# Conditioned top-2 mixture of experts with three-layer MLP experts

A Trainium2 kernel in Tile, and a series of changes to it. Each change is traced through the code, then its result is given.

The kernel gates 4096 tokens, ranks them per expert, and gathers their rows by indirect DMA into tiles of `BT = 128` tokens; after the first `F` tiles, up to `SLOTS = 4` tiles of one expert form a unit. For units of several tiles, `Fast` computes layers one and two as seven block products in PSUM banks taken from `PB`, with ScalarE copying partial sums and VectorE combining them into `hid[0]` and `hid[1]`. Layer three runs through `layer3`, `Wide` or `Duo`, and each finished tile is scaled and sent by an indirect DMA that adds into the output rows, except the last one sent, which is written plainly. Weights stream through the rings `w1r`, `w2r` and `w3r`, and the tail is traced once per entry of `ARMS` under `tc.Switch`. Instructions are issued in program order under `tc.manual_schedule()`; the framework derives the semaphores from tile accesses, and `add_manual_dep` and `declare_no_dep` adjust some edges, mostly those of the scatters.

## The inputs

The reference program's inputs, by name, type and shape:

~~~text
x: float32 [64, 64, 256]
cond_256: float32 [64, 64]
L0_cond_rms_w: float32 [256]
L0_cond_wg_W: float32 [256, 8]
L0_cond_wg_b: float32 [8]
L0_cond_gg_W: float32 [64, 8]
L0_cond_gg_b: float32 [8]
L0_cond_W1: float32 [8, 256, 512]
L0_cond_b1: float32 [8, 512]
L0_cond_W2: float32 [8, 512, 512]
L0_cond_b2: float32 [8, 512]
L0_cond_W3: float32 [8, 512, 256]
L0_cond_b3: float32 [8, 256]
~~~

## The kernel

This version passes the check below. Parts that the changes do not touch are left out, as marked.

~~~python
from contextlib import ExitStack
import numpy as np
import concourse.bass as bass
import concourse.tile as tile
from concourse import mybir
from concourse.bass import ts
from concourse.masks import make_identity
from concourse._compat import with_exitstack
F32 = mybir.dt.float32
F16 = mybir.dt.float16
I32 = mybir.dt.int32
AF = mybir.ActivationFunctionType
ALU = mybir.AluOpType
AX = mybir.AxisListType
EPS = 1e-6
BIG = 3.0e38
CU = 4
SHAPES = [
    (5, 6, (125, 120, 117, 112, 96, 88, 77, 68)),
    (5, 5, (127, 124, 123, 116, 113, 108, 95, 86)),
    (6, 3, (128, 126, 121, 119, 116, 109, 96, 93)),
    (7, 4, (118, 96, 94, 91, 87, 79, 74, 70)),
# ... lines 23 to 63 left out
):
    nc = tc.nc
    V = nc.vector
    P = 128
    B, S, H = x.shape
    G = cond.shape[1]
    E, _, M = W1.shape
    NT = B * S
    NI = NT // P
    TPB = 4
    NG = NI // TPB
    HC = H // P
    MC = M // P
    REP = P // B
    TOPK = 2
    NA = 8
    GA = NA // TPB
    NB = NI - NA
    BT = 128
    SQ = 32
    NPAIR = NT * TOPK
    F = E - 1
    NREST = (NPAIR - max(0, TOPK - E + F) * BT + E * (BT - 1)) // BT
    NSURE = (NPAIR - F * BT) // BT
    NQ = (NSURE - 3 * E) // 4
    NP = (NSURE - E - 4 * NQ) // 2
    KN = 3
    NQT = min(q for q, _, _ in SHAPES)
    NS = len(SHAPES)
    RING, RING2 = 3, 4
    SLOTS = 4
    FULL, HALF, ONE = SLOTS * BT // CU, 2 * BT // CU, BT // CU
    M2, HB = M // 2, MC // 2
    GC = 16
    NCH = TOPK * NI // GC
# ... lines 99 to 104 left out
    const = ctx.enter_context(tc.tile_pool(name="const", bufs=1))
    wall = ctx.enter_context(tc.tile_pool(name="wall", bufs=1))
    psum = ctx.enter_context(tc.tile_pool(name="psum", bufs=1, space=bass.MemoryType.PSUM))
    PB = [psum.tile([P, 512], F32, tag=f"pb{k}", name=f"pb{k}") for k in range(8)]
    def buf(pool, shape, name, dt=F32):
        return pool.tile(shape, dt, tag=name, name=name)
    rings = {}
    def ring(pool, shape, tag, bufs, b, dt=F32):
        if tag not in rings:
            rings[tag] = [buf(pool, shape, f"{tag}_{k}", dt) for k in range(bufs)]
        return rings[tag][b % bufs]
    rwT = const.tile([P, HC], F32, name="rwT")
    wg_in = const.tile([P, HC, E], F32, name="wg_in")
    cond_sb = const.tile([B, G], F32, name="cond_sb")
    gg_sb = const.tile([G + 2, E], F32, name="gg_sb")
    vecs = const.tile([2 * E * MC, P], F32, name="vecs")
    b3_sb = const.tile([P, E, H], F32, name="b3_sb")
    w1r = [wall.tile([P, HC, M], F32, name=f"w1r{k}") for k in range(RING)]
    w2r = [wall.tile([P, MC, M], F32, name=f"w2r{k}") for k in range(RING2)]
    w3r = [wall.tile([P, MC, H], F32, name=f"w3r{k}") for k in range(RING)]
    big = wall.tile([P, NG - GA, TPB, H], F32, name="big")
    bigf = big.rearrange("p j k h -> p (j k h)")
    hid = [wall.tile([P, MC, SLOTS * BT], F32, name=f"hid{k}") for k in range(2)]
    ident = const.tile([P, P], F32, name="ident")
# ... lines 129 to 132 left out
    ones = const.tile([P, P], F32, name="ones")
    V.memset(ones, 1.0)
    ones16 = const.tile([P, P], F16, name="ones16")
    V.memset(ones16, 1.0)
    tri = const.tile([P, P], F16, name="tri")
# ... lines 138 to 140 left out
    ntri = const.tile([P, P], F16, name="ntri")
# ... lines 142 to 145 left out
    fresh = const.tile([P, NB, E], F32, name="fresh")
    V.memset(fresh, 0.0)
    V.memset(fresh[:, :, 0:1], -BIG)
    iotx = const.tile([P, P, GC], F16, name="iotx")
    nc.gpsimd.iota(iotx, [[1, P], [0, GC]], base=0, channel_multiplier=0, allow_small_or_imprecise_dtypes=True)
    iot = const.tile([P, 1], F32, name="iot")
    nc.gpsimd.iota(iot, [[0, 1]], base=0, channel_multiplier=1, allow_small_or_imprecise_dtypes=True)
    KE = KN * E
    eidx = const.tile([P, E], F32, name="eidx")
    nc.gpsimd.iota(eidx, [[1, E]], base=0, channel_multiplier=0, allow_small_or_imprecise_dtypes=True)
    firsts = const.tile([P, E], F32, name="firsts")
    nc.gpsimd.memset(firsts, float(BT))
    nc.gpsimd.memset(firsts[:, F:E], 0.0)
    shp = const.tile([P, NS, E + 2], F32, name="shp")
    known = [
# ... lines 161 to 163 left out
    each = np.ascontiguousarray(np.broadcast_to(np.array(known, np.float32), (P, NS, E + 2)))
    nc.gpsimd.dma_start(shp, nc.inline_tensor(each, name="shapes").ap())
    whole = const.tile([P, GC, NREST], F16, name="whole")
    OFFA = NT // 2 - 4
    assert OFFA % NI >= NA
    toka = const.tile([P, NA], F32, name="toka")
    nc.gpsimd.iota(toka, [[1, NA]], base=-OFFA, channel_multiplier=NI, allow_small_or_imprecise_dtypes=True)
    both = const.tile([P, P // 2], F32, name="both")
    nc.gpsimd.tensor_tensor(both, ident[:, 0 : P // 2], ident[:, P // 2 : P], ALU.add)
    quad = const.tile([P, SQ], F32, name="quad")
    nc.gpsimd.tensor_tensor(quad, both[:, 0:SQ], both[:, SQ : 2 * SQ], ALU.add)
    idxA = const.tile([P, E], I32, name="idxA")
    idxR = const.tile([P, NREST], I32, name="idxR")
    ebt = const.tile([P, 1], I32, name="ebt")
    nex = const.tile([P, 1], I32, name="nex")
    shut = const.tile([P, 1], F32, name="shut")
    vT = const.tile([P, 2, E, MC], F32, name="vT")
    xin = [big[:, j % (NG - GA)] for j in range(NG)]
    def load_x(j, n=1):
# ... lines 183 to 186 left out
    gx = ctx.enter_context(tc.tile_pool(name="gx", bufs=1))
    def t2(name, n, dt=F32):
        return buf(gx, [P, n], name, dt)
    def t3(name, n):
        return buf(gx, [P, n, E], name)
    def te(name, dt=F32):
        return buf(gx, [P, E], name, dt)
# ... lines 194 to 203 left out
    TB = [PB[k] for k in (0, 1, 2, 5, 4)]
    def squares(i, eng):
# ... lines 206 to 208 left out
        else:
            V.tensor_tensor_reduce(sqs[eng], xi, xi, 1.0, 0.0, ALU.mult, ALU.add, ss[:, i : i + 1])
    def turn(j, c, n, eng, bank):
        turn_pe(j, c, bank)
        turn_copy(n, eng, bank)
    def turn_pe(j, c, bank, ks=range(TPB)):
        for k in ks:
            nc.tensor.transpose(TB[bank][:, ts(k, P)], xin[j][:, k, ts(c, P)], ident)
    def turned(n):
        return hid[1 - n // 4][:, n % 4] if n < 8 else (qs[0] + mixA[2:])[n - 8]
    def turn_copy(n, eng, bank):
        tp, xTc = TB[bank], turned(n)
        if eng == "V":
            V.tensor_copy(xTc, tp)
        else:
            nc.scalar.copy(xTc, tp)
# ... lines 225 to 233 left out
    HT = TPB * P // 2
    def gates_2(bufs, bank, order):
        for q, c in order:
            for h in range(2):
# ... lines 238 to 244 left out
                )
    def upright_2(dst):
        gtp = dst[:, 0:HT].rearrange("p (k r) -> p k r", k=2)
        for k in range(2):
            nc.tensor.transpose(gtp[:, k], gTs[:, ts(k, P)], ident)
        return gtp.rearrange("p k (q e) -> p q k e", q=4)[:, :, :, 0:E]
    def upright(bank):
        gtp = bank.rearrange("p (k r) -> p k r", k=TPB)
        for k in range(TPB):
# ... lines 254 to 264 left out
    def busy(n):
        one = nc.const_aps.tensor(1.0, [P, P], F32)
        for _ in range(n):
            nc.tensor.matmul(PB[3][:, 0:P], lhsT=one, rhs=one, start=True, stop=True)
        nc.tensor.matmul(PB[3][:, 0 : P // 2], lhsT=one, rhs=one[:, 0 : P // 2], start=True, stop=True)
    class Part:
# ... lines 271 to 288 left out
        def over_e(self, t):
            return t.unsqueeze(2).to_broadcast([P, self.n, E])
        def over_i(self, t):
            return t.unsqueeze(1).to_broadcast([P, self.n, E])
        def along(self, t):
            return t.unsqueeze(2).to_broadcast([P, E, self.n])
# ... lines 295 to 354 left out
        def totals(self):
            at = self.inc[:, 0 : 1 + E * self.n : self.n]
            nc.tensor.matmul(self.tot, lhsT=ones16, rhs=at, start=True, stop=True)
        def pick(self, dst):
            self.pick_all()
            self.pick_sum(dst)
        def pick_all(self):
            V.tensor_tensor(self.pre, self.slot.unsqueeze(1).to_broadcast([P, TOPK, E, self.n]), self.ohe, ALU.mult)
        def pick_sum(self, dst):
            with nc.allow_low_precision(reason="one term of the sum is not 0, and ranks are exact"):
                V.tensor_reduce(dst, self.pre.rearrange("p k e i -> p k i e"), AX.X, ALU.add)
        def exps(self):
            nc.scalar.activation(self.w, self.w, AF.Exp)
            nc.scalar.activation(self.t["d2"], self.t["d2"], AF.Exp)
# ... lines 369 to 373 left out
        def first_of(self, eng):
            eng.tensor_tensor(
                self.cw8, self.ohe[:, 0].rearrange("p e i -> p i e"), self.over_e(self.t["den"]), ALU.mult
            )
        def spread(self, cwd, cw8, i0, eng=nc.gpsimd, queue=nc.gpsimd):
            eng.tensor_tensor(self.w, self.ohe[:, 1].rearrange("p e i -> p i e"), self.over_e(self.t["d2"]), ALU.mult)
            eng.tensor_tensor(self.cw8, self.cw8, self.w, ALU.add)
# ... lines 381 to 387 left out
    def load_weights(e, parts=(0, 1, 2)):
        for k in parts:
            dst, src = (
                (w1r[e % RING], W1[e].rearrange("(p c) m -> p c m", c=HC)),
                (w2r[e % RING2], W2[e].rearrange("(c p) n -> p c n", p=P)),
                (w3r[e % RING], W3[e].rearrange("(c p) h -> p c h", p=P)),
            )[k]
            loads.append(nc.sync.dma_start(dst, src))
    squares_late = []
    left = [NA + i for i in (0, 1, 4, 5, 2, 3, 6, 7)] + list(range(NA + 8, NI))
    def some(n):
        for _ in range(n):
            squares(left.pop(0), "V")
    def first_part():
# ... lines 402 to 409 left out
            load_x(j)
        nc.scalar.sqrt(warm, ones[:, 0:E])
        V.memset(epsb, H * EPS)
        V.memset(wg_sb, 0.0)
        V.memset(condT[G : G + 2, :, :], 1.0)
        V.memset(cw8B, 0.0)
        for k in range(3):
            V.memset(ring(run, [P, H], "xg", 3, k), 0.0)
        V.memset(cgR, 0.0)
        busy(8)
        rwp, cps, gps = PB[7][:, P : P + HC], PB[7][0:G, 2 * P : 2 * P + B], PB[7][:, 3 * P : 3 * P + E]
        for i in (2, 3):
            squares(i, "A")
        for i in (0, 1):
# ... lines 424 to 426 left out
        squares(TPB + 2, "A")
        nc.tensor.transpose(rwp, rw2, ident[:HC, :HC])
        V.tensor_copy(rwT, rwp)
        V.scalar_tensor_tensor(
            wg_sb[:, :, 0:E], wg_in, float(H) ** 0.5, rwT.unsqueeze(2).to_broadcast([P, HC, E]), ALU.mult, ALU.mult
        )
        squares(TPB, "V")
# ... lines 434 to 481 left out
        pA.pick(lo16A.rearrange("p (k i) -> p k i", k=TOPK))
        tabA = PB[7][:, 0:E]
        GH = GC // 4
        for g0 in range(0, GC, GH):
            hs = slice(g0, g0 + GH)
            V.tensor_tensor(
                ohA[:, :, hs], iotx[:, :, hs], lo16A[:, hs].unsqueeze(1).to_broadcast([P, P, GH]), ALU.is_equal
            )
            for g in range(g0, g0 + GH):
                nc.tensor.matmul(tabA, lhsT=ohA[:, :, g], rhs=mvA[:, g, :], start=(g == 0), stop=(g == GC - 1))
            if g0 + GH < GC:
                turn_pe(j0, 0, 3, [g0 // GH])
        pA.totals()
        turn_pe(j0, 0, 3, [TPB - 1])
        turn_copy(8, "A", 3)
        V.tensor_scalar(sa[:, 0:E], tabA, 0.0, float(NT), ALU.is_equal, ALU.mult)
        V.scalar_tensor_tensor(idxA, tabA, float(OFFA), sa[:, 0:E], ALU.add, ALU.add)
        V.tensor_copy(totA1, pA.tot)
        some(3)
    def other_loads():
        sent = nc.gpsimd.memset(shut, 0.0)
        load_weights(1, (0,))
        tc.add_manual_dep(
            loads[2].ins,
            sent.ins.name,
            mybir.DependencyInfo(mybir.DependencyClass.Sync, mybir.DependencyReason.DATA),
            reason="the first tile's rows are asked for first",
        )
        load_weights(0, (2,))
        load_weights(1, (1,))
        load_weights(2, (0,))
        nc.sync.dma_start(b3_sb[:, 0:2], b3[0:2].unsqueeze(0).to_broadcast([P, 2, H]))
        load_weights(1, (2,))
        load_weights(2, (1,))
# ... lines 516 to 539 left out
    def third_part():
        nc.scalar.copy(gTs[:, 0:HT], PB[7][:, 0:HT])
        some(len(left))
# ... lines 543 to 553 left out
    def rest():
# ... lines 555 to 578 left out
        def down(t):
            return t.unsqueeze(2).to_broadcast([P, E, E])
# ... lines 581 to 671 left out
        LW, HW = P * GC // 2, NREST * GC // 2
        homes = (0, HW + 3 * (LW + HW))
        assert homes[1] + HW <= NG * TPB * H - GA * TPB * H
        def cols(c):
            return slice(c * GC, (c + 1) * GC)
        def high_at(c):
            h0 = homes[c % 2]
            return bigf[:, h0 : h0 + HW].bitcast(F16).rearrange("p (g t) -> p g t", g=GC)
        def across(c):
            return hi16[:, cols(c)].unsqueeze(2).to_broadcast([P, GC, NREST])
# ... lines 682 to 724 left out
    def ranks_of_rest():
        pB.ranks()
        pB.totals()
    run = ctx.enter_context(tc.tile_pool(name="run", bufs=1))
# ... lines 729 to 742 left out
    ARMS = list(shapes())
    plan = ARMS[0][0:NQT]
    def width(u):
        return BT if u < F else CU * plan[u - F][1]
    def size(u):
        return (width(u) + BT - 1) // BT
    def paired(u):
        return size(u) > 1
    def tiles(u):
        b = u if u < F else F + plan[u - F][0]
        return list(range(b, b + size(u)))
    def turn_of(u, k):
        return (u if u < F else F + sum(size(v) for v in range(F, u))) + k
    def within(u, k):
        return slice(k * BT, min(k * BT + BT, width(u)))
    def slots(u):
        n = size(u)
        s0 = 0 if n > 2 else u * n % SLOTS
        return slice(s0, s0 + n)
    def index(b):
        return idxA[:, b : b + 1] if b < F else idxR[:, b - F : b - F + 1]
    def fetch(dst, src, b):
        return nc.gpsimd.indirect_dma_start(
            out=dst,
# ... lines 767 to 778 left out
    def gather(b):
        fetches.append(fetch(ring(run, [P, H], "xg", 3, b), xrows, b))
    def gather_unit(u):
        for k, b in enumerate(tiles(u)):
            fetches.append(fetch(xgR[(u - F) % 2][:, k], xrows, b))
    NCG = 16
# ... lines 785 to 792 left out
    def passing(u):
        return scr[u % 3][0 : len(tiles(u)) * P // SQ]
    def stow(u):
        nc.sync.dma_start(
            passing(u).rearrange("q r f -> r q f"),
            xgR[(u - F) % 2][:, 0 : size(u)].rearrange("r s (g f) -> r (s g) f", g=P // SQ),
        )
# ... lines 800 to 827 left out
    def arena(t, sizes):
        views, at = [], 0
        for n in sizes:
            views.append(t[:, at : at + n])
            at += n
        return views
    SW1, SW2, ST1, ST2 = HC // 2 * M2, HB * M2, HC // 2 * SLOTS // 2 * BT, HB * SLOTS // 2 * BT
    iotf = iotx.rearrange("p r g -> p (r g)").bitcast(F32)
    hotf = ohA.rearrange("p r g -> p (r g)").bitcast(F32)
    *s2, qa, qb, qc = arena(bigf, [SW2] * 4 + [ST2] * 3)
    s2 = [t.rearrange("p (c m) -> p c m", c=HB) for t in s2]
    s1 = [t.rearrange("p (c m) -> p c m", c=HC // 2) for t in arena(iotf, [SW1] * 4)]
    mixA = arena(hotf, [ST2] * 2) + arena(buf(run, [P, 2 * ST2], "mixB"), [ST2] * 2)
    mixX = arena(buf(run, [P, 4 * ST1], "mixX"), [ST1] * 4)
    qs = [arena(buf(run, [P, 3 * ST2], "q1s"), [ST2] * 3), [qa, qb, qc]]
    UEA = [[PB[0], PB[1], PB[2]], [PB[4], PB[7], PB[3]]]
    def expert(u, engine):
        b = tiles(u)[0]
        _, (e,) = nc.values_load_multi_w_load_instructions(
            ebt[b - F : b - F + 1, 0:1],
            engines=[engine],
            min_val=0,
            max_val=E - 1,
            skip_runtime_bounds_check_because="a count of E - 1 comparisons",
        )
        return bass.ds(e, 1)
    QUEUES = {mybir.EngineType.SP: nc.sync, mybir.EngineType.Activation: nc.scalar}
    def stream_1(u, engine=mybir.EngineType.Activation):
        e = expert(u, engine)
        QUEUES[engine].dma_start(w1r[u % RING], W1[e].rearrange("e (p c) m -> p (e c) m", c=HC))
    def stream_2(u, engine=mybir.EngineType.Activation):
        e = expert(u, engine)
        QUEUES[engine].dma_start(w2r[u % RING2], W2[e].rearrange("e (c p) n -> p (e c) n", p=P))
    def stream_3(u, engine=mybir.EngineType.Activation):
        e = expert(u, engine)
        QUEUES[engine].dma_start(w3r[u % RING], W3[e].rearrange("e (c p) h -> p (e c) h", p=P))
    def streams(u, end):
        if F < u + 2 < end:
            stream_1(u + 2)
        if F < u + 1 < end:
            stream_2(u + 1)
            stream_3(u + 1)
# ... lines 870 to 877 left out
    def scales(u):
        for k, b in enumerate(tiles(u)):
            cw = ring(run, [P, 1], "cw", 8, turn_of(u, k))
            V.tensor_copy(cw, cgs[b][:, ex[u]])
            cgs[b] = cw
    def scaled(u, eng="V"):
# ... lines 884 to 898 left out
        ww[u].append(cws)
    def scaled_onto(u, k, old):
        b = tiles(u)[k]
        cw = cgs.pop(b)
# ... lines 903 to 933 left out
    class Fast:
        def __init__(self, u, l):
# ... lines 936 to 941 left out
            self.t = [t[:, 0 : self.k * self.w].rearrange("p (c t) -> p c t", c=self.k) for t in mix]
        def tall(self, t):
            return t.rearrange("p (c t) -> p c t", c=HB)
        def src(self, i, j):
# ... lines 946 to 949 left out
            return xT[:, c].rearrange("p c s t -> p c (s t)")[:, :, i0 : i0 + self.w]
        def dst(self, i, j):
            return hid[self.l][:, i * HB : (i + 1) * HB, j * self.w : (j + 1) * self.w]
        def blocks(self):
# ... lines 954 to 959 left out
        def fold(self):
            a11, a12, a22, s1_, s2_, s3_, s4_ = self.blocks()
            if self.l:
                a21 = ww[self.u][2][:, 0:HB, M2:M]
            else:
                a21 = ww[self.u][0][:, 0 : HC // 2, M2:M]
            V.tensor_tensor(s1_, a21, a22, ALU.add)
            yield
            V.tensor_tensor(s2_, s1_, a11, ALU.subtract)
            yield
            V.tensor_tensor(s3_, a11, a21, ALU.subtract)
            yield
            V.tensor_tensor(s4_, a12, s2_, ALU.subtract)
            yield
# ... lines 974 to 983 left out
        def mix(self, k):
            t, b = self.t, self.src
            d, x, y = ((0, b(0, 1), b(0, 0)), (1, b(1, 1), t[0]), (2, b(1, 1), b(0, 1)), (3, b(1, 0), t[1]))[k - 1]
            V.tensor_tensor(t[d], x, y, ALU.subtract)
        def p(self, k):
            a11, a12, a22, s1_, s2_, s3_, s4_ = self.blocks()
            t, b = self.t, self.src
            bank, w, x, new = {
                1: (self.U, a11, b(0, 0), True),
                2: (self.A, a12, b(1, 0), not self.seeded),
                3: (self.X, s4_, b(1, 1), False),
                4: (self.U, a22, t[3], False),
                5: (self.X, s1_, t[0], True),
                6: (self.U, s2_, t[1], False),
                7: (self.U, s3_, t[2], False),
            }[k]
            for n in range(HB):
                for c in range(self.k):
                    nc.tensor.matmul(
                        bank[:, ts(n, self.w)],
                        lhsT=w[:, c, ts(n, P)],
                        rhs=x[:, c],
                        start=new and n == 0 and c == 0,
                        stop=n == HB - 1 and c == self.k - 1,
                        skip_group_check=True,
                    )
            if k == 1 and self.seeded:
                nc.scalar.copy(self.A, self.U)
            elif k in (1, 5, 6):
                nc.scalar.copy(self.q[(1, 6, 5).index(k)], self.tall(self.X if k == 5 else self.U))
        def c11(self):
            if self.seeded:
                for n in range(HB):
                    self.relu(n, self.dst(0, 0)[:, n], self.tall(self.A)[:, n])
                return
            V.tensor_tensor(self.dst(0, 0), self.tall(self.A), self.q[0], ALU.add)
        def c12(self):
            V.tensor_tensor(self.dst(0, 1), self.tall(self.X), self.q[1], ALU.add)
        def c22(self):
            V.tensor_tensor(self.dst(1, 1), self.tall(self.U), self.q[2], ALU.add)
        def p4_apart(self, bank):
            a22, out = self.blocks()[2], bank[:, 0 : HB * self.w]
            for n in range(HB):
                for c in range(self.k):
                    nc.tensor.matmul(
                        out[:, ts(n, self.w)],
                        lhsT=a22[:, c, ts(n, P)],
                        rhs=self.t[3][:, c],
                        start=n == 0 and c == 0,
                        stop=n == HB - 1 and c == self.k - 1,
                        skip_group_check=True,
                    )
            nc.scalar.copy(self.q[0], self.tall(out))
        def c21(self):
            V.tensor_tensor(self.dst(1, 0), self.tall(self.U), self.q[0], ALU.add)
        def r2(self):
            for n in range(HB):
                x = self.dst(1, 0)[:, n]
                self.relu(HB + n, x, x)
        def relu(self, n, out, src):
            nc.scalar.activation(out, src, AF.Relu, bias=ww[self.u][1][:, self.l, n : n + 1])
        def r1(self):
            for n in range(HB):
                x = hid[self.l][:, n, self.w * self.seeded : 2 * self.w]
                self.relu(n, x, x)
        def r22(self):
            for n in range(HB):
                x = self.dst(1, 1)[:, n]
                self.relu(HB + n, x, x)
        def r21(self):
            for n in range(HB):
                self.relu(HB + n, self.dst(1, 0)[:, n], self.tall(self.U)[:, n])
    ys = buf(run, [P, SLOTS, H], "ys")
    b3d = buf(run, [P, E, H // 2], "b3d")
    def b3_differences(es):
        V.tensor_tensor(b3d[:, es], b3_sb[:, es, H // 2 : H], b3_sb[:, es, 0 : H // 2], ALU.subtract)
    def y_of(u, k):
        if F - 2 <= u < F:
            return ring(run, [P, H], "xg", 3, u + 2)
        return ys[:, slots(u).start + k]
    class Wide:
# ... lines 1065 to 1075 left out
        def fold(self):
            (b11, b12), (b21, b22), t = *self.b, self.t
            V.tensor_tensor(t[0], b12, b11, ALU.subtract)
            V.tensor_tensor(t[1], b22, t[0], ALU.subtract)
            V.tensor_tensor(t[2], b22, b12, ALU.subtract)
            V.tensor_tensor(t[3], b21, t[1], ALU.subtract)
        def mix(self, k):
            (a11, a21), (a12, a22), s = *self.a, self.s
            x, y, op = {
                1: (a21, a22, ALU.add),
                2: (s[0], a11, ALU.subtract),
                3: (a11, a21, ALU.subtract),
                4: (a12, s[1], ALU.subtract),
            }[k]
            V.tensor_tensor(s[k - 1], x, y, op)
        def p(self, k):
            (a11, a21), (a12, a22), s = *self.a, self.s
            (b11, b12), (b21, b22), t = *self.b, self.t
            bank, a, b, new = {
                1: (self.U, a11, b11, True),
                2: (self.A, a12, b21, False),
                3: (self.X, s[3], b22, False),
                4: (self.U, a22, t[3], False),
                5: (self.X, s[0], t[0], True),
                6: (self.U, s[1], t[1], False),
                7: (self.U, s[2], t[2], False),
            }[k]
            for j in range(2):
                for c in range(HB):
                    nc.tensor.matmul(
                        bank[:, ts(j, H // 2)],
                        lhsT=a[:, c, ts(j, P)],
                        rhs=b[:, c],
                        start=new and j == 0 and c == 0,
                        stop=j == 1 and c == HB - 1,
                        skip_group_check=True,
                    )
            if k == 1:
                nc.scalar.copy(self.A, self.U)
            elif k in (5, 6):
                nc.scalar.copy(self.q[(6, 5).index(k)], self.X if k == 5 else self.U)
        def y(self, j, i):
            return ys[:, 2 * j : 2 * j + 2, ts(i, H // 2)]
        def c(self, j, i):
            bank, q = {(0, 0): (self.A, None), (0, 1): (self.X, 0), (1, 1): (self.U, 1), (1, 0): (self.U, None)}[j, i]
            src = bank.rearrange("p (k h) -> p k h", k=2)
            if q is None:
                nc.scalar.copy(self.y(j, i), src)
            else:
                V.tensor_tensor(self.y(j, i), src, self.q[q].rearrange("p (k h) -> p k h", k=2), ALU.add)
    class Duo(Wide):
        def __init__(self, u):
            super().__init__(u)
            self.a = [[hid[1][:, ts(i, HB), ts(j, BT)] for j in range(2)] for i in range(2)]
            self.s = [t[:, 0 : HB * BT].rearrange("p (c t) -> p c t", c=HB) for t in mixA]
            self.U, self.X, self.A = (PB[k][:, 0 : H // 2] for k in (5, 6, 3))
            self.q = [t[:, 0 : H // 2] for t in qs[1]]
            self.cw = [cgs.pop(b) for b in tiles(u)]
            self.last = PB[3][:, H : 2 * H]
            e = expert(u, mybir.EngineType.Activation)
            self.b3 = b3_sb[:, e].rearrange("p e h -> p (e h)")
            nc.scalar.copy(self.U, self.b3[:, 0 : H // 2])
            nc.scalar.copy(self.X, b3d[:, e].rearrange("p e h -> p (e h)"))
            if size(u) > 2:
                n = rows(u, 2)
                nc.scalar.copy(self.last[0:n], self.b3[0:n])
        def p(self, k):
            (a11, a21), (a12, a22), s = *self.a, self.s
            (b11, b12), (b21, b22), t = *self.b, self.t
            bank, a, b = {
                1: (self.U, a11, b11),
                2: (self.A, a12, b21),
                3: (self.X, s[3], b22),
                4: (self.U, a22, t[3]),
                5: (self.X, s[0], t[0]),
                6: (self.U, s[1], t[1]),
                7: (self.U, s[2], t[2]),
            }[k]
            for c in range(HB):
                nc.tensor.matmul(
                    bank, lhsT=a[:, c], rhs=b[:, c], start=False, stop=c == HB - 1, skip_group_check=True
                )
            if k == 1:
                nc.scalar.copy(self.A, self.U)
            elif k == 6:
                nc.scalar.mul(self.q[0], self.U, self.cw[0])
            elif k == 5:
                nc.scalar.mul(self.q[1], self.X, self.cw[1])
        def c(self, j, i):
            y = y_of(self.u, j)[:, ts(i, H // 2)]
            bank, q = {(0, 0): (self.A, None), (0, 1): (self.X, 0), (1, 1): (self.U, 1), (1, 0): (self.U, None)}[j, i]
            if q is None:
                nc.scalar.mul(y, bank, self.cw[j])
            else:
                V.scalar_tensor_tensor(y, bank, self.cw[j], self.q[q], ALU.mult, ALU.add)
        def third(self):
            cols, w3 = within(self.u, 2), ww[self.u][3]
            n = cols.stop - cols.start
            for c in range(MC):
                nc.tensor.matmul(
                    self.last[0:n],
                    lhsT=hid[1][:, c, cols],
                    rhs=w3[:, c, :],
                    start=False,
                    stop=c == MC - 1,
                    skip_group_check=True,
                )
        def third_out(self):
            n = rows(self.u, 2)
            nc.scalar.mul(y_of(self.u, 2)[0:n], self.last[0:n], self.cw[2][0:n])
        def send(self, k):
            send(self.u, tiles(self.u)[k], y_of(self.u, k), rows(self.u, k), False)
    def duo(u):
        return size(u - 1) == 3 and size(u) > 2
    def sums(u, k):
        bank, part = {1: (u % 2, 0), 4: (k // 2, k % 2)}.get(size(u), (k % 2, k // 2))
        return PB[5 + bank][:, ts(part, H)]
    def layer3(u, which=None, order=range(MC)):
        w3 = ww[u][3]
        for k in which or range(size(u)):
            for i, n in enumerate(order):
                cols = within(u, k)
                nc.tensor.matmul(
                    sums(u, k)[0 : cols.stop - cols.start], lhsT=hid[1][:, n, cols], rhs=w3[:, n, :], start=(i == 0), stop=(i == MC - 1)
                )
    def layer3_of(u, ns):
        w3 = ww[u][3]
        for n in ns:
            nc.tensor.matmul(
                sums(u, 0)[0:BT], lhsT=hid[1][:, n, 0:BT], rhs=w3[:, n, :], start=(n == 0), stop=(n == MC - 1)
            )
    def rows(u, k):
        cols = within(u, k)
        return cols.stop - cols.start
    def narrow(u, k):
        return size(u) == 3 and k == 2 and rows(u, k) <= SQ
    def parts_of(u, k):
        w3, n = ww[u][3], SQ
        cols, apart = slice(k * BT, k * BT + n), P // n
        for c in range(MC):
            q = c % apart
            nc.tensor.matmul(
                sums(u, k)[q * n : q * n + n],
                lhsT=hid[1][:, c, cols],
                rhs=w3[:, c, :],
                start=(c < apart),
                stop=(c >= MC - apart),
            )
        nc.scalar.copy(y_of(u, k), sums(u, k))
    def joined(u, k):
        nc.tensor.matmul(sums(u, k)[0:SQ], lhsT=quad, rhs=y_of(u, k), start=True, stop=True)
    def give(u, which=None, summed=False, written=False, held=None):
        bs, cws = tiles(u), ww[u][4]
        given.setdefault(u, 0)
        for k in which or range(size(u)):
            b = bs[k]
            cw, bc = cws[k]
            n = within(u, k).stop - k * BT
            y = y_of(u, k)
            src = y if summed else sums(u, k)
            V.scalar_tensor_tensor(y[0:n], src[0:n], cw[0:n], bc[0:n], ALU.mult, ALU.add)
            if held is None:
                send(u, b, y, n, written)
            else:
                held.append((u, b, y, n, written))
            given[u] += 1
        if given[u] == len(bs):
            ww.pop(u)
    def send(u, b, y, n, written):
        if u not in opened:
            opened[u] = True
            adds.append([])
        add = nc.gpsimd.indirect_dma_start(
            out=orows,
            out_offset=bass.IndirectOffsetOnAxis(ap=index(b)[0:n], axis=0),
            in_=y[0:n],
            in_offset=None,
            bounds_check=NT - 1,
            oob_is_err=False,
            **({} if written else {"compute_op": ALU.add}),
        )
        if reads and not written:
            tc.declare_no_dep(add.ins, reads[0].ins, reason="the tiles of a unit are of one expert: no token twice")
        if b < F:
            for f in fills[1:]:
                tc.declare_no_dep(add.ins, f.ins, reason="the first F tiles hold tokens of the first part alone")
        behind = list(adds[-2]) if len(adds) > 1 else [fills[0]]
        if b >= F and not behind_fills:
            behind += fills[1:]
            behind_fills.append(b)
        for a in adds[-1]:
            tc.declare_no_dep(add.ins, a.ins, reason="the tiles of a unit are of one expert: no token twice")
        for a in behind:
            tc.add_manual_dep(
                add.ins,
                a.ins.name,
                mybir.DependencyInfo(mybir.DependencyClass.Sync, mybir.DependencyReason.DATA),
                reason="a token's row is read and written back",
            )
        adds[-1].append(add)
    given = {}
    opened, held, first_folds = {}, [], []
    reads = []
    behind_fills = []
    NF = 4
    def head_step(u):
        if u + 3 < F:
            gather(u + 3)
        for k in range(3 * u, min(3 * u + 3, F)):
            gather_cw(k)
        layer1(u, {1: ranks_of_rest} if u == 2 else None)
        if u == 0:
# ... lines 1288 to 1290 left out
            load_weights(u + RING, (1,))
            nc.sync.dma_start(b3_sb[:, 2:4], b3[2:4].unsqueeze(0).to_broadcast([P, 2, H]))
            third_part()
            squares(squares_late.pop(), "A")
            layer2(u, {0: lambda: squares(squares_late.pop(), "A"), 1: last_upright, 2: lambda: transpose_x(1)})
            stage_1(1)
# ... lines 1297 to 1345 left out
        if u == F - 2:
            stream_1(F + 1, mybir.EngineType.SP)
            nc.sync.dma_start(b3_sb[:, 6:8], b3[6:8].unsqueeze(0).to_broadcast([P, 2, H]))
    def fill(k, queue=nc.scalar):
        i = NA + k * (NB // NF)
        f = queue.dma_start(our[:, i : i + NB // NF, :], xr[:, i : i + NB // NF, :])
        for a in sum(adds, []):
            tc.declare_no_dep(f.ins, a.ins, reason="the first F tiles hold tokens of the first part alone")
        fills.append(f)
    def fetches_of(u, last):
        far = F + 1 < u + 2 < last
        if far:
            gather_unit(u + 2)
            stow(u + 2)
        return far
    def step(u, last):
        far = fetches_of(u, last)
        if u == last:
            old = xgR[(u - F) % 2][:, 0]
            reads.append(fetch(old, orows, tiles(u - 1)[0]))
        if u < last:
            layer1(u)
            if u >= F:
                streams(u, last)
        if u + 1 < last:
            gather_cw(u + 1)
        while held:
            send(*held.pop(0))
        if u - 1 >= F:
            scales(u - 1)
        if u < last:
            scaled(u - 1)
        if u + 1 < last:
            stage_1(u + 1)
            if u + 1 > F:
                transpose_x(u + 1)
        folds = iter(())
        if u == F - 1:
            stow(F + 1)
            shuffle(F + 1)
            stream_2(F + 1, mybir.EngineType.SP)
            for _ in Fast(F, 0).fold():
                pass
            folds = first_folds.append(Fast(F, 1).fold()) or iter(())
            for _ in range(2):
                next(first_folds[0])
        if far:
            shuffle(u + 2)
        if u == last:
            ww[u - 1].append({})
            for k in reversed(range(size(u - 1))):
                scaled_onto(u - 1, k, None if k else old)
                layer3(u - 1, [k], (2, 3, 0, 1) if 2 * k * BT >= width(u - 1) else range(MC))
                give(u - 1, [k], written=k == 0)
            reads.clear()
            return
        layer3(u - 1)
        if u == F - 1:
            stream_1(F + 2, mybir.EngineType.SP)
            stream_3(F + 1, mybir.EngineType.SP)
        give(u - 1, held=held if u == F - 1 else None)
        for _ in folds:
            pass
    def step_fast(u, last):
# ... lines 1410 to 1437 left out
        if u == F:
# ... lines 1439 to 1441 left out
            f.mix(4)
            for _ in first_folds.pop():
                pass
            f.p(6)
# ... lines 1446 to 1449 left out
            f.c22()
            f.r22()
            g.mix(1)
            f.p4_apart(PB[3])
            fill(1)
            f.c21()
            f.r2()
            g.mix(2)
            give(u - 1)
            g.mix(3)
            b3_differences(slice(F - 1, E))
            stage_1(u + 1)
            g.mix(4)
            for _ in nf.fold():
                pass
        elif size(u - 1) == SLOTS:
            before, third = Fast(u - 1, 1), Wide(u - 1)
            scales(u - 1)
            if u == CUT - 1:
                streams(u, last)
            f.p(1)
            if u == F + 1:
                fill(2)
            before.c22()
            before.r22()
            for k in (1, 2, 3):
                g.sum_of(k)
# ... lines 1477 to 1526 left out
            if fast_next:
                for _ in nf.fold():
                    pass
            give(u - 1, (2, 3), True)
            g.mix(4)
        elif duo(u):
            before = Fast(u - 1, 1)
            scales(u - 1)
            f.p(1)
            before.c22()
            before.r22()
            before.p(3)
            f.p(5)
            before.c12()
            before.r1()
            pair = Duo(u - 1)
            pair.fold()
            before.p(4)
            before.r21()
            pair.mix(1)
            pair.mix(2)
            pair.mix(3)
            f.p(2)
            f.c11()
            f.p(6)
            pair.mix(4)
            pair.p(1)
            f.p(3)
            f.c12()
# ... lines 1556 to 1591 left out
        else:
# ... lines 1593 to 1612 left out
            streams(u, last)
            for _ in staged:
                pass
            first, then, last_ = {2: ([0], [1], []), 3: ([0], [1], [2]), 4: ([0, 1], [2], [3])}[n]
            layer3(u - 1, first)
            f.p(7)
            thin = [k for k in last_ if narrow(u - 1, k)]
            for k in thin:
                parts_of(u - 1, k)
            if n > 2:
                g.mix(1)
            f.c22()
            f.r22()
            if n == 2:
                g.mix(1)
# ... lines 1628 to 1633 left out
            give(u - 1, then)
            g.mix(2)
            g.mix(3)
            if fast_next:
                for _ in nf.fold():
                    pass
            for k in thin:
                joined(u - 1, k)
            if last_ and not thin:
                layer3(u - 1, last_)
            g.mix(4)
            if last_:
                give(u - 1, last_)
        if follows:
            transpose_x(u + 1)
        if far:
            shuffle(u + 2)
        if fast_next:
            for k in (1, 2, 3, 4):
                nf.mix(k)
        for k in (1, 5, 6, 2):
            g.p(k)
        g.c11()
        g.p(7)
        if not fast_next:
            g.c22()
            g.r22()
# ... lines 1661 to 1665 left out
    def steps(u0, u1, last):
        for u in range(u0, u1):
            if u < last and paired(u):
                step_fast(u, last)
            else:
                step(u, last)
                if u < last:
                    layer2(u)
            if u == last - 2:
                nc.gpsimd.drain()
    CUT = F + NQT - 2
    ENGS = (
# ... lines 1678 to 1683 left out
    EARLY = (mybir.EngineType.DVE, mybir.EngineType.Activation)
    with tc.manual_schedule():
# ... lines 1686 to 1695 left out
        def until(label):
            while label is not None and next(other) != label:
                pass
# ... lines 1699 to 1701 left out
        for u in range(F - 1, CUT):
            if u == CUT - 3:
                _, (arm,) = nc.values_load_multi_w_load_instructions(
                    nex[0:1, 0:1],
                    min_val=0,
                    max_val=len(ARMS) - 1,
                    skip_runtime_bounds_check_because="the number of a shape of the tail",
                )
            elif u >= CUT - 2:
                tc.switch_hint({e: arm for e in ENGS if (e in EARLY) == (u == CUT - 2)}, len(ARMS), "tail")
            steps(u, u + 1, F + NQT + 1)
    kept = (ww, ex, cgs, given, opened)
    state = [{k: list(v) if isinstance(v, list) else v for k, v in d.items()} for d in kept]
    done = [list(a) for a in adds]
    for k in tc.Switch(arm, len(ARMS), hint="tail"):
        for d, old in zip(kept, state):
            d.clear()
            d.update({b: list(v) if isinstance(v, list) else v for b, v in old.items()})
        adds[:] = [list(a) for a in done]
        plan[:] = ARMS[k]
        last = F + len(plan)
        with tc.manual_schedule():
            steps(CUT, last + 1, last)
_INS = [
# ... lines 1726 to 1728 left out
_OUTS = [((64, 64, 256), "float32")]
def kernel(**inputs):
# ... lines 1731 to 1737 left out
    for name in _INS:
        a = _np.ascontiguousarray(inputs[name])
        arrays[f"in_{name}_dram"] = a
        args.append(nc.dram_tensor(f"in_{name}_dram", a.shape, _mybir.dt.from_np(a.dtype), kind="ExternalInput").ap())
    for i, (shape, dtype) in enumerate(_OUTS):
        dt = _mybir.dt.from_np(_np.dtype(dtype))
        args.append(nc.dram_tensor(f"out_{i}_dram", shape, dt, kind="ExternalOutput").ap())
# ... lines 1745 to 1750 left out
~~~

## The check

Each version is built for the chip and then run in the instruction-level simulator with its race detector on. The run must end, and the outputs must be finite and agree with the reference within bounds. A version can fail by a data race (a PSUM bank conflict among them), a semaphore race, a deadlock, NaN or inf, wrong values, a read of memory that it has not written, or a refusal by the build. The simulator fills memory that was never written with NaN and refuses most reads of bytes that still belong to an earlier tile. Tile gives a tile its slot at its first write; tiles of one tag take their slots in the order in which the code first writes them, while other ready work may be reordered; a deadlock over slots is found when the kernel is built.

## Change 1, to the kernel above

This one passes the check and is taken as given; a later change starts from it.

~~~diff
--- before.py
+++ after.py
@@ -1616,9 +1616,6 @@
             first, then, last_ = {2: ([0], [1], []), 3: ([0], [1], [2]), 4: ([0, 1], [2], [3])}[n]
             layer3(u - 1, first)
             f.p(7)
-            thin = [k for k in last_ if narrow(u - 1, k)]
-            for k in thin:
-                parts_of(u - 1, k)
             if n > 2:
                 g.mix(1)
             f.c22()
@@ -1637,9 +1634,7 @@
             if fast_next:
                 for _ in nf.fold():
                     pass
-            for k in thin:
-                joined(u - 1, k)
-            if last_ and not thin:
+            if last_:
                 layer3(u - 1, last_)
             g.mix(4)
             if last_:
~~~

## Change 2, on top of change 1

This one passes the check and is taken as given; some later changes start from it.

~~~diff
--- before.py
+++ after.py
@@ -841,7 +841,10 @@
     mixX = arena(buf(run, [P, 4 * ST1], "mixX"), [ST1] * 4)
     qs = [arena(buf(run, [P, 3 * ST2], "q1s"), [ST2] * 3), [qa, qb, qc]]
     UEA = [[PB[0], PB[1], PB[2]], [PB[4], PB[7], PB[3]]]
+    chosen = {}
     def expert(u, engine):
+        if (u, engine) in chosen:
+            return chosen[u, engine]
         b = tiles(u)[0]
         _, (e,) = nc.values_load_multi_w_load_instructions(
             ebt[b - F : b - F + 1, 0:1],
@@ -850,7 +853,8 @@
             max_val=E - 1,
             skip_runtime_bounds_check_because="a count of E - 1 comparisons",
         )
-        return bass.ds(e, 1)
+        chosen[u, engine] = bass.ds(e, 1)
+        return chosen[u, engine]
     QUEUES = {mybir.EngineType.SP: nc.sync, mybir.EngineType.Activation: nc.scalar}
     def stream_1(u, engine=mybir.EngineType.Activation):
         e = expert(u, engine)
@@ -1016,7 +1020,10 @@
                 for n in range(HB):
                     self.relu(n, self.dst(0, 0)[:, n], self.tall(self.A)[:, n])
                 return
-            V.tensor_tensor(self.dst(0, 0), self.tall(self.A), self.q[0], ALU.add)
+            x = self.dst(0, 0)
+            V.tensor_tensor(x, self.tall(self.A), self.q[0], ALU.add)
+            for n in range(HB):
+                self.relu(n, x[:, n], x[:, n])
         def c12(self):
             V.tensor_tensor(self.dst(0, 1), self.tall(self.X), self.q[1], ALU.add)
         def c22(self):
@@ -1044,7 +1051,7 @@
             nc.scalar.activation(out, src, AF.Relu, bias=ww[self.u][1][:, self.l, n : n + 1])
         def r1(self):
             for n in range(HB):
-                x = hid[self.l][:, n, self.w * self.seeded : 2 * self.w]
+                x = hid[self.l][:, n, self.w : 2 * self.w]
                 self.relu(n, x, x)
         def r22(self):
             for n in range(HB):
@@ -1134,11 +1141,11 @@
             self.last = PB[3][:, H : 2 * H]
             e = expert(u, mybir.EngineType.Activation)
             self.b3 = b3_sb[:, e].rearrange("p e h -> p (e h)")
+            self.b3d = b3d[:, e].rearrange("p e h -> p (e h)")
+        def seed(self):
             nc.scalar.copy(self.U, self.b3[:, 0 : H // 2])
-            nc.scalar.copy(self.X, b3d[:, e].rearrange("p e h -> p (e h)"))
-            if size(u) > 2:
-                n = rows(u, 2)
-                nc.scalar.copy(self.last[0:n], self.b3[0:n])
+            nc.scalar.copy(self.X, self.b3d)
+            nc.scalar.copy(self.last, self.b3)
         def p(self, k):
             (a11, a21), (a12, a22), s = *self.a, self.s
             (b11, b12), (b21, b22), t = *self.b, self.t
@@ -1169,12 +1176,11 @@
             else:
                 V.scalar_tensor_tensor(y, bank, self.cw[j], self.q[q], ALU.mult, ALU.add)
         def third(self):
-            cols, w3 = within(self.u, 2), ww[self.u][3]
-            n = cols.stop - cols.start
+            w3 = ww[self.u][3]
             for c in range(MC):
                 nc.tensor.matmul(
-                    self.last[0:n],
-                    lhsT=hid[1][:, c, cols],
+                    self.last,
+                    lhsT=hid[1][:, c, ts(2, BT)],
                     rhs=w3[:, c, :],
                     start=False,
                     stop=c == MC - 1,
@@ -1194,9 +1200,8 @@
         w3 = ww[u][3]
         for k in which or range(size(u)):
             for i, n in enumerate(order):
-                cols = within(u, k)
                 nc.tensor.matmul(
-                    sums(u, k)[0 : cols.stop - cols.start], lhsT=hid[1][:, n, cols], rhs=w3[:, n, :], start=(i == 0), stop=(i == MC - 1)
+                    sums(u, k), lhsT=hid[1][:, n, ts(k, BT)], rhs=w3[:, n, :], start=(i == 0), stop=(i == MC - 1)
                 )
     def layer3_of(u, ns):
         w3 = ww[u][3]
@@ -1207,23 +1212,6 @@
     def rows(u, k):
         cols = within(u, k)
         return cols.stop - cols.start
-    def narrow(u, k):
-        return size(u) == 3 and k == 2 and rows(u, k) <= SQ
-    def parts_of(u, k):
-        w3, n = ww[u][3], SQ
-        cols, apart = slice(k * BT, k * BT + n), P // n
-        for c in range(MC):
-            q = c % apart
-            nc.tensor.matmul(
-                sums(u, k)[q * n : q * n + n],
-                lhsT=hid[1][:, c, cols],
-                rhs=w3[:, c, :],
-                start=(c < apart),
-                stop=(c >= MC - apart),
-            )
-        nc.scalar.copy(y_of(u, k), sums(u, k))
-    def joined(u, k):
-        nc.tensor.matmul(sums(u, k)[0:SQ], lhsT=quad, rhs=y_of(u, k), start=True, stop=True)
     def give(u, which=None, summed=False, written=False, held=None):
         bs, cws = tiles(u), ww[u][4]
         given.setdefault(u, 0)
@@ -1453,6 +1441,7 @@
             f.p4_apart(PB[3])
             fill(1)
             f.c21()
+            g.p(1)
             f.r2()
             g.mix(2)
             give(u - 1)
@@ -1465,9 +1454,9 @@
         elif size(u - 1) == SLOTS:
             before, third = Fast(u - 1, 1), Wide(u - 1)
             scales(u - 1)
+            f.p(1)
             if u == CUT - 1:
                 streams(u, last)
-            f.p(1)
             if u == F + 1:
                 fill(2)
             before.c22()
@@ -1532,14 +1521,15 @@
         elif duo(u):
             before = Fast(u - 1, 1)
             scales(u - 1)
+            pair = Duo(u - 1)
             f.p(1)
             before.c22()
+            pair.seed()
             before.r22()
             before.p(3)
             f.p(5)
             before.c12()
             before.r1()
-            pair = Duo(u - 1)
             pair.fold()
             before.p(4)
             before.r21()
@@ -1646,7 +1636,7 @@
         if fast_next:
             for k in (1, 2, 3, 4):
                 nf.mix(k)
-        for k in (1, 5, 6, 2):
+        for k in (5, 6, 2) if u == F else (1, 5, 6, 2):
             g.p(k)
         g.c11()
         g.p(7)
@@ -1705,7 +1695,7 @@
             elif u >= CUT - 2:
                 tc.switch_hint({e: arm for e in ENGS if (e in EARLY) == (u == CUT - 2)}, len(ARMS), "tail")
             steps(u, u + 1, F + NQT + 1)
-    kept = (ww, ex, cgs, given, opened)
+    kept = (ww, ex, cgs, given, opened, chosen)
     state = [{k: list(v) if isinstance(v, list) else v for k, v in d.items()} for d in kept]
     done = [list(a) for a in adds]
     for k in tc.Switch(arm, len(ARMS), hint="tail"):
~~~

## Change 3, on top of change 2

~~~diff
--- before.py
+++ after.py
@@ -168,10 +168,6 @@
     assert OFFA % NI >= NA
     toka = const.tile([P, NA], F32, name="toka")
     nc.gpsimd.iota(toka, [[1, NA]], base=-OFFA, channel_multiplier=NI, allow_small_or_imprecise_dtypes=True)
-    both = const.tile([P, P // 2], F32, name="both")
-    nc.gpsimd.tensor_tensor(both, ident[:, 0 : P // 2], ident[:, P // 2 : P], ALU.add)
-    quad = const.tile([P, SQ], F32, name="quad")
-    nc.gpsimd.tensor_tensor(quad, both[:, 0:SQ], both[:, SQ : 2 * SQ], ALU.add)
     idxA = const.tile([P, E], I32, name="idxA")
     idxR = const.tile([P, NREST], I32, name="idxR")
     ebt = const.tile([P, 1], I32, name="ebt")
~~~

The change deletes the constant tiles `both` and `quad` together with the two GpSimd additions that filled them from `ident`. Two things are to be checked: whether no remaining instruction reads `both` or `quad`, and whether the instructions around them, such as the `toka` iota and the readers of `ident`, keep every ordering they need without those two additions.

`quad` was the `lhsT=quad` operand of `joined`, which summed the four 32-row partial products of `parts_of`. The version it starts from has deleted `joined`, `parts_of` and their calls. `both` was the operand of the addition that made `quad`, from `both[:, 0:SQ]` and `both[:, SQ : 2 * SQ]`, and that addition goes here too. The chain from `ident` through `both` and `quad` to `joined` is removed whole, so no operand is left dangling.

The `toka` iota writes its own tile and takes no operand from `ident`. Neither of the two additions writes `ident`, so they held no edge to its other readers, such as `nc.tensor.transpose(rwp, rw2, ident[:HC, :HC])` and `turn_pe`; each of those depends on the writer of `ident` through its own access. The framework emits a wait wherever an instruction's required tick is ahead of what its engine has observed, so a GpSimd instruction that the removed waits had covered receives its own. The tiles freed 256 and 128 bytes per partition in a `bufs=1` pool where each had its own tag, so no slot rotation changes.

Verdict: it passes the check.

Result: the version passed the check.

## Change 4, to the kernel above

~~~diff
--- before.py
+++ after.py
@@ -1016,7 +1016,10 @@
                 for n in range(HB):
                     self.relu(n, self.dst(0, 0)[:, n], self.tall(self.A)[:, n])
                 return
-            V.tensor_tensor(self.dst(0, 0), self.tall(self.A), self.q[0], ALU.add)
+            x = self.dst(0, 0)
+            V.tensor_tensor(x, self.tall(self.A), self.q[0], ALU.add)
+            for n in range(HB):
+                self.relu(n, x[:, n], x[:, n])
         def c12(self):
             V.tensor_tensor(self.dst(0, 1), self.tall(self.X), self.q[1], ALU.add)
         def c22(self):
@@ -1044,7 +1047,7 @@
             nc.scalar.activation(out, src, AF.Relu, bias=ww[self.u][1][:, self.l, n : n + 1])
         def r1(self):
             for n in range(HB):
-                x = hid[self.l][:, n, self.w * self.seeded : 2 * self.w]
+                x = hid[self.l][:, n, self.w : 2 * self.w]
                 self.relu(n, x, x)
         def r22(self):
             for n in range(HB):
~~~

The change makes the unseeded `c11` apply the biased relu to its own block, and limits `r1` to the second block of columns in every case. Two things are to be checked: whether each column of `hid[self.l]` receives its bias and relu exactly once on every path, and whether `ww[self.u][1]` and the summed block are ready when `c11` issues the activations.

The unseeded branch of `c11` stores its sum in `x = self.dst(0, 0)`, columns 0 to `self.w - 1` of chunks 0 to `HB - 1`, and then passes each `x[:, n]` through `relu`. The seeded branch fills the same block by `relu` from `self.A` and returns. `r1` now takes columns `self.w` to `2 * self.w`, the block that `c12` stores, whichever branch ran. `c21` and `c22` store chunks from `HB` up, which `r2` and `r22` serve. A `before.r1()` that follows an earlier step's `g.c11()` therefore leaves the first block alone, and each column gets its bias and relu once.

The sum is written by VectorE and read by ScalarE through the same `x`, so the framework puts a semaphore between them; the `HB` slices are disjoint and updated in place. The bias is `ww[self.u][1]`, entry 1 of the unit's list. The seeded branch reads that entry in this same method, and for unit `F` `Fast(F, 1).fold()` has read entry 2 of the list in the preceding step. Every new wait points back to an instruction traced earlier, so no circle can form, and `g.mix` reads finished values.

Verdict: it passes the check.

Result: the version passed the check.

## Change 5, on top of change 2

~~~diff
--- before.py
+++ after.py
@@ -168,11 +168,8 @@
     assert OFFA % NI >= NA
     toka = const.tile([P, NA], F32, name="toka")
     nc.gpsimd.iota(toka, [[1, NA]], base=-OFFA, channel_multiplier=NI, allow_small_or_imprecise_dtypes=True)
-    both = const.tile([P, P // 2], F32, name="both")
-    nc.gpsimd.tensor_tensor(both, ident[:, 0 : P // 2], ident[:, P // 2 : P], ALU.add)
-    quad = const.tile([P, SQ], F32, name="quad")
-    nc.gpsimd.tensor_tensor(quad, both[:, 0:SQ], both[:, SQ : 2 * SQ], ALU.add)
     idxA = const.tile([P, E], I32, name="idxA")
+    rowA = const.tile([P, E], I32, name="rowA")
     idxR = const.tile([P, NREST], I32, name="idxR")
     ebt = const.tile([P, 1], I32, name="ebt")
     nex = const.tile([P, 1], I32, name="nex")
@@ -413,8 +410,6 @@
         V.memset(wg_sb, 0.0)
         V.memset(condT[G : G + 2, :, :], 1.0)
         V.memset(cw8B, 0.0)
-        for k in range(3):
-            V.memset(ring(run, [P, H], "xg", 3, k), 0.0)
         V.memset(cgR, 0.0)
         busy(8)
         rwp, cps, gps = PB[7][:, P : P + HC], PB[7][0:G, 2 * P : 2 * P + B], PB[7][:, 3 * P : 3 * P + E]
@@ -494,10 +489,11 @@
         pA.totals()
         turn_pe(j0, 0, 3, [TPB - 1])
         turn_copy(8, "A", 3)
+        V.tensor_scalar(rowA, tabA, float(OFFA), None, ALU.add)
         V.tensor_scalar(sa[:, 0:E], tabA, 0.0, float(NT), ALU.is_equal, ALU.mult)
         V.scalar_tensor_tensor(idxA, tabA, float(OFFA), sa[:, 0:E], ALU.add, ALU.add)
         V.tensor_copy(totA1, pA.tot)
-        some(3)
+        some(1)
     def other_loads():
         sent = nc.gpsimd.memset(shut, 0.0)
         load_weights(1, (0,))
@@ -1138,13 +1134,14 @@
             self.U, self.X, self.A = (PB[k][:, 0 : H // 2] for k in (5, 6, 3))
             self.q = [t[:, 0 : H // 2] for t in qs[1]]
             self.cw = [cgs.pop(b) for b in tiles(u)]
-            self.last = PB[3][:, H : 2 * H]
+            self.last = PB[2][:, 0:H]
             e = expert(u, mybir.EngineType.Activation)
             self.b3 = b3_sb[:, e].rearrange("p e h -> p (e h)")
             self.b3d = b3d[:, e].rearrange("p e h -> p (e h)")
         def seed(self):
             nc.scalar.copy(self.U, self.b3[:, 0 : H // 2])
             nc.scalar.copy(self.X, self.b3d)
+        def seed_third(self):
             nc.scalar.copy(self.last, self.b3)
         def p(self, k):
             (a11, a21), (a12, a22), s = *self.a, self.s
@@ -1172,23 +1169,35 @@
             y = y_of(self.u, j)[:, ts(i, H // 2)]
             bank, q = {(0, 0): (self.A, None), (0, 1): (self.X, 0), (1, 1): (self.U, 1), (1, 0): (self.U, None)}[j, i]
             if q is None:
-                nc.scalar.mul(y, bank, self.cw[j])
+                return nc.scalar.mul(y, bank, self.cw[j])
             else:
                 V.scalar_tensor_tensor(y, bank, self.cw[j], self.q[q], ALU.mult, ALU.add)
         def third(self):
             w3 = ww[self.u][3]
             for c in range(MC):
-                nc.tensor.matmul(
-                    self.last,
-                    lhsT=hid[1][:, c, ts(2, BT)],
-                    rhs=w3[:, c, :],
-                    start=False,
-                    stop=c == MC - 1,
-                    skip_group_check=True,
-                )
+                for r, h in self.groups():
+                    nc.tensor.matmul(
+                        self.last[r, h],
+                        lhsT=hid[1][:, c, 2 * BT : 2 * BT + r.stop - r.start],
+                        rhs=w3[:, c, h],
+                        start=False,
+                        stop=c == MC - 1,
+                        skip_group_check=True,
+                    )
+        def groups(self):
+            n = rows(self.u, 2)
+            g = SQ if n <= SQ else 2 * SQ if n <= 2 * SQ else P
+            h = H * g // P
+            return [(slice(q * g, q * g + g), slice(q * h, q * h + h)) for q in range(P // g)]
         def third_out(self):
-            n = rows(self.u, 2)
-            nc.scalar.mul(y_of(self.u, 2)[0:n], self.last[0:n], self.cw[2][0:n])
+            n, y, cw = rows(self.u, 2), y_of(self.u, 2), self.cw[2]
+            gs = self.groups()
+            if len(gs) == 1:
+                nc.scalar.mul(y[0:n], self.last[0:n], cw[0:n])
+                return
+            for r, h in gs:
+                nc.scalar.copy(y[0:n, h], self.last[r.start : r.start + n, h])
+            nc.scalar.mul(y[0:n], y[0:n], cw[0:n])
         def send(self, k):
             send(self.u, tiles(self.u)[k], y_of(self.u, k), rows(self.u, k), False)
     def duo(u):
~~~

The change drops `both`, `quad` and the `xg` zero fill, adds `rowA`, postpones two `squares`, moves `Duo.last` to `PB[2]`, splits its seed into `seed_third`, and computes `third` in column groups. Two things are to be checked: whether `self.last` holds the `b3` seed when `third` accumulates onto it, and whether every `xg` row is written before it is read.

After the diff `seed` copies the first half of `self.b3` into `self.U` and `self.b3d` into `self.X` and ends. The copy `nc.scalar.copy(self.last, self.b3)` now belongs to `seed_third`. The duo branch calls `pair.seed()`; `seed_third` is a name that this diff introduces, so the lines outside it, taken from a version without that name, hold no call to it. `self.last` has moved to `PB[2][:, 0:H]`, a bank that `UEA[0]` also lists, and `third` issues every matmul with `start=False`.

The Trainium skill ("PSUM — Partial Sum Buffer") states that such a matmul adds where the written bit is set and overwrites where it is clear. It thus lands on that bank's leftovers or stands alone, and `b3` is absent both ways. `third_out` scales this by `cw`, and the rows of the third tile reach the output without their bias.

An empty slot's `idxA` entry is 2044 + 4096 = 6140, past `NT - 1`, so the lost zero fill concerns empty slots of `xg`. Units handled by `Duo` are gathered into `xgR`, so that fill plays no part here. Whether such an empty slot exists depends on the routing; the missing seed spoils the output wherever the routing selects an arm in which `Duo` handles a unit of three tiles, so the output values are wrong there.

Verdict: it gives wrong values.

Result: the version gave wrong values.

~~~text
output 0 (64, 64, 256): relative error 8.229e-02 (under 2e-2 is asked for); farthest at (59, 59, 71): 1.6340525150299072 for -0.8872755169868469
~~~
